# A change to a kernel

A Trainium2 kernel in raw Bass. Each change is traced through the code before it is run; then its result is given, and at the end why.

## The inputs

From the reference program:

~~~python
kernel_name = 'mk_conv_preact_d4_conv_nchw32_r2_b2d618'
~~~

The reference program's inputs, by name, type and shape:

~~~text
x: float32 [4, 32, 256, 256]
L0_conv_weight: float32 [32, 32, 3, 3]
L0_conv_bias: float32 [32]
L1_conv_weights1: float32 [32, 32, 32, 32]
L1_conv_weights2: float32 [32, 32, 32, 32]
L2_conv_conv_w: float32 [32, 32]
L2_conv_conv_b: float32 [32]
L3_conv_conv_w: float32 [1152, 201]
L3_conv_bn_gamma: float32 [1152]
L3_conv_bn_beta: float32 [1152]
L3_conv_bn_mean: float32 [1152]
L3_conv_bn_var: float32 [1152]
~~~

## The kernel

This version passes the check below. Parts that the changes do not touch are left out, as marked.

~~~python
from contextlib import ExitStack
import concourse.bass as bass
from concourse import mybir
ALU = mybir.AluOpType
ACT = mybir.ActivationFunctionType
AX = mybir.AxisListType
F32 = mybir.dt.float32
BF16 = mybir.dt.bfloat16
F32R = mybir.dt.float32r
ds = bass.ds
B, C, H, W = 4, 32, 256, 256
P = 128
HO, WO = H // 2, W // 2
PW = WO + 2
IMG_N = (HO + 2) * PW
MODES = 32
RT = 4
NT = HO // RT
TILE = RT * WO
NPOOL = 5
KW = 52
TAPS3 = 9
FEAT = C * 3
EPS = 1e-5
NCH, CR = 8, 16
CN = CR * WO
L1PE = NT + 8 + 2
NPAIR = NT // 2
RP = 2 * RT
STRIP = (RP + 2) * PW
ARENA = 24064
LINKS = 152
WR_DONE = (1, 0, 4, 6, 2, 3, 5, 7)
WR_DVE = (1, 4, 6)
MIX_ROWS = 20
MAXV = 127.0
MAGIC = 12582912.0
MAX_ROWS = [(0, 0), (0, 2), (2, 0), (2, 2), (1, 0), (1, 2), (0, 1), (2, 1), (1, 1)]
CST = {}
# ... lines 40 to 44 left out
CST_N = _n
def shifts(radius, m, n):
    found = [(d, 2 * d + m - n + radius) for d in (-1, 0, 1)]
    found = [(d, k) for d, k in found if 0 <= k <= 2 * radius]
    return found[0][0], found[0][1], len(found)
def pool_windows(parity):
    return [(i * H // NPOOL - parity + 1) // 2 for i in range(NPOOL)]
def build(nc, x, w0, b0, w2, b2, mixw, w3a, w3b, bn, cst, out):
    with ExitStack() as ctx:
        def sb(name, n, dt=F32):
            return ctx.enter_context(nc.sbuf_tensor(name, [P, n], dt))
        def sem(name):
            return ctx.enter_context(nc.semaphore(name))
# ... lines 58 to 60 left out
        img = sb("img", IMG_N)
        consts = sb("consts", CST_N)
        w0q = sb("w0q", 288, BF16)
        taps0 = sb("taps0", 9 * P, BF16)
        w2r = sb("w2r", P)
        w3h = [sb(f"w3h{k}", 9 * P, F32R) for k in range(2)]
        w3l = [sb(f"w3l{k}", 9 * P, F32R) for k in range(2)]
        bnst = sb("bnst", NT * 6)
        small = sb("small", 160)
        psum = ctx.enter_context(nc.psum_tensor("psum", [P, 8, 512], F32))
        SMALL_BANK = 6
        gn_dram = nc.dram_tensor("gn_dram", (P, IMG_N), F32, kind="Internal").ap()
        mx_dram = nc.dram_tensor("mx_dram", (TAPS3, HO * WO), F32, kind="Internal").ap()
        grid = img[:, :].rearrange("p (r w) -> p r w", w=PW)
        def rows(r, n, c=1, w=WO):
            return grid[:, ds(r, n), c:c + w]
        def tile4(ap):
            return ap.rearrange("p (r w) -> p r w", w=WO)
        def cs(name, p0=0, p1=P):
            return consts[p0:p1, CST[name][0]:CST[name][1]]
        def wk(off, n, p0=0, p1=P):
            return work[p0:p1, off:off + n]
        used = [0]
        def col(n=1):
            used[0] += n
            assert used[0] <= 160
            return small[:, used[0] - n:used[0]]
# ... lines 88 to 95 left out
        zero = sb("zero", 64)
        def wkr(off, n):
            return workr[:, off:off + n]
        xa = [wk(4096 * k, 4096) for k in range(2)]
        junk = [wk(8192 + 2048 * k, 2048).bitcast(BF16) for k in range(2)]
        bnrow = [wk(1152 * k, 1152) for k in range(8)]
        zrow = wk(9216, 1152)
        w3_raw = [wk(12288 + 1152 * k, 1152) for k in range(2)]
        w0f = wk(14592, 288)
        q16 = work[:, 0:IMG_N // 2].bitcast(BF16)
        qgrid = q16.rearrange("p (r w) -> p r w", w=PW)
        ybuf = [wk(8450 + 2048 * k, 2048) for k in range(2)]
# ... lines 108 to 132 left out
        s2_t = wk(11700, 2 * 8 * PW)
        f1_t = wk(13784, 2 * TILE)
        f2_t = wk(14808, 2 * TILE)
        feath = [[wkr(15832 + TILE * (4 * k + f), TILE) for f in range(2)] for k in range(2)]
        featl = [[wkr(15832 + TILE * (4 * k + 2 + f), TILE) for f in range(2)] for k in range(2)]
        pd_t = [wk(19928 + 512 * k, 512) for k in range(6)]
        acc_t = [wk(23000 + 512 * k, 512) for k in range(2)]
        mxt = wk(19928, 512)
        mz = wk(20440, 512)
        s_const, s_fill = sem("s_const"), sem("s_fill")
        s_xa = [sem(f"s_xa{k}") for k in range(2)]
        s_minmax, s_sums = sem("s_minmax"), sem("s_sums")
        s_mom0, s_mom0ps, s_var0, s_root0 = sem("s_mom0"), sem("s_mom0ps"), sem("s_var0"), sem("s_root0")
        s_amax, s_amaxps, s_adiag, s_adps = sem("s_amax"), sem("s_amaxps"), sem("s_adiag"), sem("s_adps")
        s_bnrow, s_bnvar, s_bnroot, s_w3, s_biasrow = (sem("s_bnrow"), sem("s_bnvar"), sem("s_bnroot"),
                                                       sem("s_w3"), sem("s_biasrow"))
# ... lines 149 to 162 left out
        s_gn3, s_gnd = sem("s_gn3"), sem("s_gnd")
        s_mxp, s_mxr, s_mxz, s_mxd = sem("s_mxp"), sem("s_mxr"), sem("s_mxz"), sem("s_mxd")
        s_striph, s_stripl, s_ones = sem("s_striph"), sem("s_stripl"), sem("s_ones")
        s_inr = [sem(f"s_inr{k}") for k in range(2)]
        s_ins, s_inm, s_half, s_fmax, s_hi, s_lo, s_two = (sem("s_ins"), sem("s_inm"), sem("s_half"), sem("s_fmax"),
                                                           sem("s_hi"), sem("s_lo"), sem("s_two"))
        s_y3, s_pd, s_acc = sem("s_y3"), sem("s_pd"), sem("s_acc")
        s_out = [sem(f"s_out{k}") for k in range(2)]
        s_held, s_res, s_ident = sem("s_held"), sem("s_res"), sem("s_ident")
        def hold(eng, s, value):
            eng.wait_ge(s, value)
            eng.sem_inc(s_held, 1)
        V, A, G, T = nc.vector, nc.scalar, nc.gpsimd, nc.tensor
        sbk = psum[:, SMALL_BANK, :]
        class Chain:
            def __init__(self, eng, s, base):
                self.eng, self.s, self.base, self.n = eng, s, base, 0
            def __call__(self, ins):
                self.n += 1
                ins.then_inc(self.s, 1)
                self.eng.wait_ge(self.s, self.base + self.n)
        block = ctx.enter_context(nc.Block())
        @block.sync
        def _(sp):
            for dst, src in ((consts[:, :], cst), (w0f, w0), (b0c, b0), (w2r[:, :], w2), (b2c, b2),
                             (w3_raw[0][0:FEAT + TAPS3, :], w3a), (w3_raw[1][0:FEAT, :], w3b)):
                sp.dma_start(dst, src).then_inc(s_const, 16)
            chunks = x.rearrange("b p (i n) -> p b i n", n=4096)
            sp.sem_inc(s_minmax, 2)
# ... lines 192 to 201 left out
            sp.wait_ge(s_zero, 1)
            sp.dma_start(mx_dram.rearrange("a n -> (a n)").rearrange("(p n) -> p n", p=P), zrow).then_inc(s_mx0, 16)
            sp.wait_ge(s_w3, 1)
            sp.dma_start(w3_raw[0][105:106, :], bnrow[5][96:97, :]).then_inc(s_biasrow, 16)
            sp.wait_ge(s_biasrow, 16)
            sp.wait_ge(s_mx0, 16)
            with sp.Fori(0, B) as b:
                for e in range(NCH):
                    sp.wait_ge(s_res, b * NT + (4 * e + 4))
                    sp.dma_start(rows(1 + CR * e, CR),
                                 x[b, :, CN * e:CN * (e + 1)].rearrange("p (r w) -> p r w", w=WO)
                                 ).then_inc(s_x[e], 16)
                for k in range(2):
                    hold(sp, s_out[k], b * (8 * NT) + 1)
                for k in range(8):
                    if k == 2:
                        hold(sp, s_l1pe, b * L1PE + (NT + 8))
                    if k == 4:
# ... lines 220 to 226 left out
                    for d in range(2):
                        sp.dma_start(mixed2[64 * s:64 * s + 64, 512 * d:512 * d + 512],
                                     mixed[64 * d:64 * d + 64, :]).then_inc(s_dup, 16)
                for e in range(NCH):
                    sp.wait_ge(s_gn3, b * NCH + (e + 1))
                    r0 = 0 if e == 0 else 1 + CR * e
                    r1 = HO + 2 if e == NCH - 1 else 1 + CR * (e + 1)
                    sp.dma_start(gn_dram[:, r0 * PW:r1 * PW], img[:, r0 * PW:r1 * PW]).then_inc(s_gnd, 16)
                byq = gn_dram.rearrange("(q c) n -> c q n", q=4)
                def load_rows(u8):
                    for jj in range(3):
                        m2, off = (0, 1) if jj == 1 else (1, jj // 2)
                        sp.dma_start(
                            s1_t[32 * jj:32 * jj + 32, :].rearrange("p (q n) -> p q n", q=2)[:, :, 0:9 * PW - 2],
                            byq[:, 2 * m2:2 * m2 + 2, ds(u8 * PW + off, 9 * PW - 2)]).then_inc(s_ins, 16)
                    for i in range(3):
                        m1, off = (0, PW) if i == 1 else (1, PW * (i // 2))
                        sp.dma_start(
                            s2_t[32 * i:32 * i + 32, :].rearrange("p (q n) -> p q n", q=2),
                            byq[:, m1:m1 + 3:2, ds(u8 * PW + off, 8 * PW)]).then_inc(s_ins, 16)
                def load_pixels(u8, k):
                    for n in range(4):
                        sp.dma_start(r_t[k][32 * n:32 * n + 32, :].rearrange("p (q n) -> p q n", q=4),
                                     byq[:, :, ds(u8 * PW, 9 * PW)]).then_inc(s_inr[k], 16)
                def load_maxima(u8):
                    sp.dma_start(f1_t[FEAT:FEAT + TAPS3, :], mx_dram[:, ds(u8 * WO, RP * WO)]).then_inc(s_inm, 16)
                def load_next(j, p):
                    u8 = j * (2 * RP) + RP * (p + 1)
                    hold(sp, s_fmax, b * NT + j * 4 + (2 * p + 2))
                    load_rows(u8)
                    hold(sp, s_pd, b * (9 * NT) + j * 36 + (18 * p + 18))
                    load_pixels(u8, (p + 1) % 2)
                    hold(sp, s_hi, b * (2 * NT) + j * 8 + (4 * p + 4))
                    hold(sp, s_lo, b * (2 * NT) + j * 8 + (4 * p + 4))
                    load_maxima(u8)
                hold(sp, s_gnd, b * (16 * NCH) + 16 * NCH)
                load_rows(0)
                load_pixels(0, 0)
                sp.wait_ge(s_mxz, b + 1)
                for n, (i, jj) in enumerate(MAX_ROWS):
                    q, r0, c0 = 2 * (jj != 1) + (i != 1), int(i == 0), int(jj == 0)
                    sp.dma_start(mx_dram[n].rearrange("(r w) -> r w", w=WO)[r0:HO, c0:WO],
                                 mz[0:HO - r0, q * WO:q * WO + WO - c0]).then_inc(s_mxd, 16)
                hold(sp, s_mxd, b * (16 * TAPS3) + 16 * TAPS3)
                sp.wait_ge(s_ones, b + 1)
                load_maxima(0)
                with sp.Fori(0, NPAIR // 2 - 1) as j:
                    load_next(j, 0)
                    load_next(j, 1)
# ... lines 276 to 279 left out
        def _(pe):
            def bank(n):
                return psum[:, n, :]
            def image_row(r):
                return img[:, r * PW + 1:r * PW + 1 + WO]
            pe.sem_inc(s_t0, 2)
            pe.wait_ge(s_const, 16 * 7)
            pe.wait_ge(s_mom0, 1)
            T.matmul(sbk[:, 0:8], cs("group"), st8, start=True, stop=True).then_inc(s_mom0ps, 1)
            pe.wait_ge(s_amax, 1)
            T.transpose(sbk[0:2, 128:256], amax2, cs("ident")).then_inc(s_amaxps, 1)
            pe.wait_ge(s_adiag, 1)
            T.matmul(sbk[:, 256:258], ones_row[0:2, :], adiag[0:2, :], start=True, stop=True).then_inc(s_adps, 1)
            pe.wait_ge(s_biasrow, 16)
            def group_stats(b, g):
                pe.wait_ge(s_gnin, b * 3 + (g + 1))
                T.matmul(sbk[:, 0:2], cs("group"), mv, start=True, stop=True).then_inc(s_gnps, 1)
            with pe.Fori(0, B) as b:
                with pe.Fori(0, NCH) as e:
                    for v in range(4):
                        if v == 0:
                            pe.wait_ge(s_q, b * (NCH + 1) + e + 1)
                        if v == 3:
                            pe.wait_ge(s_q, b * (NCH + 1) + e + 2)
                        pe.wait_ge(s_t0, b * NT + e * 4 + (v + 1))
                        for s in range(9):
                            mm = T.matmul(bank(v % 2), taps0[:, P * s:P * s + P],
                                          qgrid[:, ds(e * CR + (v * RT + s // 3), RT), s % 3:s % 3 + WO],
                                          start=(s == 0), stop=(s == 8))
                        mm.then_inc(s_conv0, 1)
                group_stats(b, 0)
                pe.wait_ge(s_x1, b * NT + (NT + 2))
                for g in range(NT):
                    if g >= 4:
                        pe.wait_ge((s_l1act, s_l1dve)[g % 2], b * 20 + (g // 2 - 1))
                    for r in range(RT):
                        mm = T.transpose(bank(2 + g % 4)[:, P * r:P * r + P], image_row(RT * g + r + 1), cs("ident"))
                    mm.then_inc(s_l1pe, 1)
                dw = cs("dftw").rearrange("p (m f) -> p m f", m=2)
                for g in range(8):
# ... lines 320 to 325 left out
                    for c in range(8):
                        for m2 in range(2):
                            at = (64 * m2 + 32 * m1 + c0 + c) * HO
                            mm = T.matmul(bank(2 + g % 4)[:, 64 * c:64 * c + 64], xt[:, at:at + HO], dw[:, m2, :],
                                          start=(m2 == 0), stop=(m2 == 1))
                    mm.then_inc(s_l1pe, 1)
                pe.wait_ge(s_row, b + 1)
                T.matmul(sbk[:, 64:96], lrow[0:C, 0:128], cs("ident", 0, C)[:, 0:C], start=True, stop=True)
# ... lines 334 to 375 left out
                with pe.Fori(0, NT // 4) as j:
                    for v in range(4):
# ... lines 378 to 382 left out
                        for s in range(9):
                            r0, c0 = (v % 2) * RT + s // 3, s % 3
                            for n, (wt, img_part) in enumerate(((taps2h, hi), (taps2h, lo), (taps2l, hi))):
                                mm = T.matmul(bank(2 + v), wt[:, P * s:P * s + P],
                                              img_part[:, r0:r0 + RT, c0:c0 + WO],
                                              start=(s + n == 0), stop=(s + n == 10))
                        mm.then_inc(s_conv2, 1)
                group_stats(b, 2)
                for g in range(NT):
                    if g % 4 == 0:
                        pe.wait_ge(s_gn3, b * NCH + (g // 4 + 1))
                    if g >= 2:
                        pe.wait_ge(s_mxr, b * NT + (g - 1))
                    for r in range(RT):
                        mm = T.transpose(bank(4 + g % 2)[:, P * r:P * r + P], image_row(RT * g + r + 1), cs("ident"))
                    mm.then_inc(s_mxp, 1)
                pe.wait_ge(s_mxr, b * NT + NT)
                for q in range(4):
                    mm = T.transpose(bank(4)[:, P * q:P * q + P], mxt[:, P * q:P * q + P], cs("ident"))
                mm.then_inc(s_mxp, 1)
                with pe.Fori(0, NT // 2) as j:
                    for k in range(2):
                        pe.wait_ge(s_hi, b * (2 * NT) + j * 4 + (2 * k + 2))
                        pe.wait_ge(s_lo, b * (2 * NT) + j * 4 + (2 * k + 2))
                        for n in range(9):
                            m = 9 * k + n
                            pe.wait_ge(s_pd, b * (9 * NT) + j * 18 + (m + 13))
                            for f, kr in ((0, FEAT + TAPS3 + 1), (1, FEAT)):
                                for i, (wt, ft) in enumerate(((w3h, feath), (w3h, featl), (w3l, feath))):
                                    mm = T.matmul(bank(m % 6), wt[f][0:kr, P * n:P * n + P], ft[k][f][0:kr, :],
                                                  start=(f + i == 0), stop=(f + i == 3))
                            mm.then_inc(s_y3, 1)
        @block.scalar
        def _(act):
            act.sem_inc(s_ident, 1)
            act.sem_inc(s_res, NT)
            with act.Fori(0, B) as b:
                for i in range(4):
                    act.wait_ge(s_xa[i % 2], b * 32 + (16 * (i // 2) + 16))
                    act.wait_ge(s_ident, b * 4 + (i + 1))
                    A.activation(junk[0], xa[i % 2], ACT.Identity, accum_out=sm[:, ds(b * 4 + i, 1)]).then_inc(s_ident, 1)
                    act.wait_ge(s_sums, b * 4 + (i + 2))
                    A.activation(junk[1], xa[i % 2], ACT.Square, accum_out=sq[:, ds(b * 4 + i, 1)]).then_inc(s_sums, 1)
            act.wait_ge(s_var0, 1)
            A.activation(sd0, ve0, ACT.Sqrt).then_inc(s_root0, 1)
            act.wait_ge(s_bnvar, 1)
            A.activation(bnrow[4], bnrow[3], ACT.Sqrt).then_inc(s_bnroot, 1)
            def root(b, g):
                act.wait_ge(s_ve, b * 3 + (g + 1))
                A.activation(sd, ve, ACT.Sqrt).then_inc(s_sd, 1)
            with act.Fori(0, B) as b:
# ... lines 434 to 454 left out
                def clear(r0, r1, half):
                    p0 = 64 * half
                    A.copy(gsp[p0:p0 + 64, r0:r1, 64 - p0:128 - p0],
                           zero[p0:p0 + 64, :].unsqueeze(1).to_broadcast([64, r1 - r0, 64])).then_inc(s_gz, 1)
# ... lines 459 to 465 left out
                for g in range(16):
                    act.wait_ge(s_inv, b * 16 + (g + 1))
                    A.copy(gsp[0:64, :, 0:64].rearrange("p r (m o) -> p o m r", m=2)[:, 2 * g:2 * g + 2, :, :],
                           psum[0:64, 2 + g % 4, :].rearrange("p (o m r) -> p o m r", o=2, m=2)).then_inc(s_inva, 1)
                root(b, 1)
                act.wait_ge(s_fsp, b + 1)
                for h in range(2):
                    A.copy(fbc[:, 400 * h:400 * h + 400], psum[:, 4 + h, 0:400]).then_inc(s_fbc, 1)
                def strip_high(r, k):
                    A.copy(striph[k], img[:, ds(r * PW, STRIP)]).then_inc(s_striph, 1)
                strip_high(0, 0)
                strip_high(RP, 1)
# ... lines 478 to 483 left out
                for e in range(NCH):
                    A.activation(rows(1 + CR * e, CR), rows(1 + CR * e, CR), ACT.Identity, bias=nmr, scale=rstd
                                 ).then_inc(s_gn3, 1)
                act.wait_ge(s_mxp, b * (NT + 1) + (NT + 1))
                A.copy(mz, psum[:, 4, :]).then_inc(s_mxz, 1)
                def high(j, k, free=True):
                    if free:
                        act.wait_ge(s_y3, b * (9 * NT) + j * 18 + (9 * k - 9))
                    for f, (src, kr) in enumerate(((f1_t, FEAT + TAPS3 + 1), (f2_t, FEAT))):
                        act.wait_ge(s_fmax, b * NT + j * 2 + (f + 1))
                        if f == 0:
                            act.wait_ge(s_inm, b * (16 * NPAIR) + j * 16 + 16)
                        A.copy(feath[k][f][0:kr, :], src[0:kr, TILE * k:TILE * k + TILE]).then_inc(s_hi, 1)
                def restore(j, k):
                    act.wait_ge(s_out[k], b * (8 * NT) + j * 16 + 1)
                    A.activation(tile4(acc_t[k]), rows(j * (2 * RT) + (k * RT + 1), RT),
                                 ACT.Identity, bias=mom[:, 0:1], scale=std).then_inc(s_res, 1)
                def store(j, k):
                    act.wait_ge(s_acc, b * (8 * NT) + j * 16 + (8 * k + 16))
                    act.dma_start(out[b, :, ds(j * (2 * TILE) + k * TILE, TILE)], acc_t[k]).then_inc(s_out[k], 16)
                for k in range(2):
                    high(0, k, free=False)
# ... lines 506 to 514 left out
        def _(pool):
            pool.sem_inc(s_acc, 8)
            pool.sem_inc(s_out[0], 1)
            pool.sem_inc(s_out[1], 1)
            G.memset(ones_row[:, :], 1.0).then_inc(s_fill, 1)
            G.memset(zero[:, :], 0.0).then_inc(s_fill, 1)
            G.memset(taps0[:, :], 0.0).then_inc(s_fill, 1)
            G.memset(img[:, :], 0.0).then_inc(s_fill, 1)
            pool.wait_ge(s_minmax, 2 + 16)
            pool.wait_ge(s_sums, 2 + 16)
            G.memset(zrow, 0.0).then_inc(s_zero, 1)
            with pool.Fori(0, B) as b:
                hold(pool, s_spec, b + 1)
                with pool.Fori(0, 2) as j:
                    for k in range(8):
                        if k not in WR_DVE:
                            pool.wait_ge(s_w[k], b * 32 + j * 16 + 16)
                            G.tensor_tensor(wr[k], wr[k], spec, ALU.mult).then_inc(s_prod, 1)
                with pool.Fori(0, NT // 2) as j:
                    for k in range(2):
                        for n in range(1, 9):
                            if n == 1:
                                pool.wait_ge(s_two, b * NT + j * 2 + (k + 1))
                                pool.wait_ge(s_res, b * NT + j * 2 + (NT + k + 1))
                            else:
                                pool.wait_ge(s_pd, b * (9 * NT) + j * 18 + (9 * k + n + 19))
                                pool.wait_ge(s_acc, b * (8 * NT) + j * 16 + (8 * k + n + 7))
                            G.tensor_tensor(acc_t[k], acc_t[k], pd_t[(9 * k + n) % 6], ALU.add).then_inc(s_acc, 1)
        @block.vector
        def _(v):
# ... lines 545 to 548 left out
            with v.Fori(0, B) as b:
                for i in range(4):
                    v.wait_ge(s_xa[i % 2], b * 32 + (16 * (i // 2) + 16))
                    V.tensor_reduce(mx[:, ds(b * 4 + i, 1)], xa[i % 2], AX.X, ALU.max)
                    V.tensor_reduce(mn[:, ds(b * 4 + i, 1)], xa[i % 2], AX.X, ALU.min).then_inc(s_minmax, 1)
            v.wait_ge(s_minmax, 2 + 16)
            v.wait_ge(s_sums, 2 + 16)
            v.wait_ge(s_const, 16 * 7)
            v.wait_ge(s_fill, 4)
            def by_batch(ap):
                return ap.rearrange("p (b i) -> p b i", i=4)
            def rsqrt(link, r, var, root, t):
                link(V.reciprocal(r, root))
                link(V.tensor_tensor(t, r, r, ALU.mult))
                link(V.tensor_tensor(t, t, var, ALU.mult))
                link(V.tensor_scalar(t, t, -0.5, 1.5, ALU.mult, ALU.add))
                link(V.tensor_tensor(r, r, t, ALU.mult))
# ... lines 566 to 568 left out
            pre(V.tensor_reduce(st8[:, 4:8], by_batch(sq), AX.X, ALU.add))
            V.tensor_scalar(st8, st8, 1.0 / (HO * WO), None, ALU.mult).then_inc(s_mom0, 1)
            v.wait_ge(s_mom0ps, 1)
            pre(V.tensor_copy(mu0, sbk[:, 0:4]))
            pre(V.tensor_tensor(ve0, mu0, mu0, ALU.mult))
            pre(V.tensor_tensor(ve0, sbk[:, 4:8], ve0, ALU.subtract))
            V.tensor_scalar(ve0, ve0, 0.0, EPS, ALU.max, ALU.add).then_inc(s_var0, 1)
            v.wait_ge(s_root0, 1)
            rsqrt(pre, rs0, ve0, sd0, a0)
# ... lines 578 to 585 left out
            V.tensor_scalar(adiag[0:2, :], cs("ident", 0, 2)[:, 0:2], tmp1[0:2, :], None, ALU.mult).then_inc(s_adiag, 1)
# ... lines 587 to 598 left out
            def place_taps(taps, radius, one):
                ts = taps.rearrange("p (dy dx n o) -> p dy dx n o", dy=3, dx=3, n=4)
                for m2 in range(2):
                    for m1 in range(2):
                        for n2 in range(2):
                            for n1 in range(2):
                                dy, ky, ny = shifts(radius, m1, n1)
                                dx, kx, nx = shifts(radius, m2, n2)
                                p0 = 64 * m2 + 32 * m1
                                last = one(ts[p0:p0 + 32, dy + 1:dy + 1 + ny, dx + 1:dx + 1 + nx, 2 * n2 + n1, :],
                                           p0, ky, ny, kx, nx)
                return last
# ... lines 611 to 623 left out
            V.scalar_tensor_tensor(out=bnrow[5], in0=bnrow[1], scalar=1.0 / TAPS3, in1=bnrow[7],
                                   op0=ALU.mult, op1=ALU.subtract).then_inc(s_w3, 1)
            v.wait_ge(s_biasrow, 16)
            for f, kr in ((0, n + 1), (1, FEAT)):
                pre(V.tensor_copy(w3h[f][0:kr, :], w3_raw[f][0:kr, :]))
                pre(V.tensor_tensor(w3l[f][0:kr, :], w3_raw[f][0:kr, :], w3h[f][0:kr, :].bitcast(F32), ALU.subtract))
            v.wait_ge(s_mx0, 16)
            with v.Fori(0, B) as b:
                link = Chain(v, s_link, b * LINKS)
                def group_norm(g):
                    link(V.bn_aggr(mv, bnst[:, :]))
                    link(V.tensor_tensor(tmp1, mv[:, 0:1], mv[:, 0:1], ALU.mult))
                    V.tensor_tensor(mv[:, 1:2], mv[:, 1:2], tmp1, ALU.add).then_inc(s_gnin, 1)
                    v.wait_ge(s_gnps, b * 3 + (g + 1))
                    link(V.tensor_copy(mom, sbk[:, 0:2]))
                    link(V.tensor_tensor(tmp1, mom[:, 0:1], mom[:, 0:1], ALU.mult))
                    link(V.tensor_tensor(ve, mom[:, 1:2], tmp1, ALU.subtract))
                    V.tensor_scalar(ve, ve, 0.0, EPS, ALU.max, ALU.add).then_inc(s_ve, 1)
                    v.wait_ge(s_sd, b * 3 + (g + 1))
                    rsqrt(link, rstd, ve, sd, tmp1)
                def stats(r, t):
                    link_n = bnst[:, ds(t * 6, 6)] if not isinstance(t, int) else bnst[:, 6 * t:6 * t + 6]
                    return V.bn_stats(link_n, rows(r, RT))
                V.tensor_copy(ab[:, 0:1], a0[:, ds(b, 1)])
                V.tensor_copy(ab[:, 1:2], o0[:, ds(b, 1)]).then_inc(s_ab, 1)
                V.memset(qgrid[:, 0:HO + 2:HO + 1, :], 0.0)
                V.memset(qgrid[:, 1:HO + 1, 0:PW:PW - 1], 0.0)
# ... lines 651 to 785 left out
                def strip_low(r, k, u):
                    v.wait_ge(s_striph, b * (NT // 2) + u + 1)
                    V.tensor_tensor(stripl[k], img[:, ds(r * PW, STRIP)], striph[k].bitcast(F32), ALU.subtract
                                    ).then_inc(s_stripl, 1)
# ... lines 790 to 809 left out
                link(V.tensor_tensor(nmr, mom[:, 0:1], rstd, ALU.mult))
                V.tensor_scalar(nmr, nmr, -1.0, None, ALU.mult).then_inc(s_rstd, 1)
                mx_rq = mxt.rearrange("p (q r) -> p r q", q=4)
                with v.Fori(0, NT // 2) as j:
                    for k in range(2):
                        v.wait_ge(s_mxp, b * (NT + 1) + j * 2 + (k + 1))
                        V.tensor_reduce(mx_rq[:, ds(j * (2 * RT) + k * RT, RT), :],
                                        psum[:, 4 + k, :].rearrange("p (r q c) -> p r q c", r=RT, q=4), AX.X, ALU.max
                                        ).then_inc(s_mxr, 1)
                V.memset(f1_t[96:128, :], 1.0).then_inc(s_ones, 1)
                s1 = s1_t.rearrange("p (m r w) -> p m r w", m=2, w=PW)
                s2 = s2_t.rearrange("p (m r w) -> p m r w", m=2, w=PW)
                f1, f2 = tile4(f1_t[0:FEAT, :]), tile4(f2_t[0:FEAT, :])
                def maxima(j, p, step):
                    base = b * NT + j * 4 + 2 * p
                    if step == 0:
                        v.wait_ge(s_ins, b * (96 * NPAIR) + j * 192 + (96 * p + 96))
                        V.tensor_tensor(f1, s1[0:FEAT, 1, 0:RP, 0:WO], s1[0:FEAT, 0, 1:RP + 1, 0:WO], ALU.max
                                        ).then_inc(s_half, 1)
                    if step == 1:
                        V.tensor_tensor(f2, s2[0:FEAT, 1, :, 0:WO], s2[0:FEAT, 0, :, 1:WO + 1], ALU.max
                                        ).then_inc(s_half, 1)
                    if step == 2:
                        v.wait_ge(s_half, base + 1)
                        V.tensor_tensor(f1, f1, s1[0:FEAT, 1, 1:RP + 1, 0:WO], ALU.max).then_inc(s_fmax, 1)
                    if step == 3:
                        v.wait_ge(s_half, base + 2)
                        V.tensor_tensor(f2, f2, s2[0:FEAT, 1, :, 1:WO + 1], ALU.max).then_inc(s_fmax, 1)
                def low(j, p, k, f):
                    kr = (FEAT + TAPS3 + 1, FEAT)[f]
                    v.wait_ge(s_hi, b * (2 * NT) + j * 8 + (4 * p + 2 * k + f + 1))
                    V.tensor_tensor(featl[k][f][0:kr, :], (f1_t, f2_t)[f][0:kr, TILE * k:TILE * k + TILE],
                                    feath[k][f][0:kr, :].bitcast(F32), ALU.subtract).then_inc(s_lo, 1)
                def pair(j, p, more=True):
                    rv = r_t[p].rearrange("p (q r w) -> p q r w", q=4, w=PW)
                    v.wait_ge(s_inr[p], b * (32 * NPAIR) + j * 64 + 64)
                    for m in range(18):
                        k, n = divmod(m, 9)
                        i, jj = divmod(n, 3)
                        q, y0, x0 = 2 * (jj != 1) + (i != 1), int(i > 0) + RT * k, int(jj > 0)
                        v.wait_ge(s_y3, b * (9 * NT) + j * 36 + (18 * p + m + 1))
                        k6, n6 = divmod(m - 6, 9)
                        if n6 == 0:
                            v.wait_ge(s_two, b * NT + j * 4 + (2 * p + k6 + 1))
                        else:
                            v.wait_ge(s_acc, b * (8 * NT) + j * 32 + (16 * p + 8 * k6 + n6 + 8))
                        V.scalar_tensor_tensor(
                            out=tile4(pd_t[m % 6]), in0=tile4(psum[:, m % 6, :]), scalar=0.0,
                            in1=rv[:, q, y0:y0 + RT, x0:x0 + WO], op0=ALU.max, op1=ALU.mult).then_inc(s_pd, 1)
                        if n == 2:
                            v.wait_ge(s_pd, b * (9 * NT) + j * 36 + (18 * p + 9 * k + 20))
                            two = pd_t[(9 * k + 1) % 6]
                            V.tensor_tensor(two, pd_t[(9 * k) % 6], two, ALU.add).then_inc(s_two, 1)
                        if m in (0, 1):
                            low(j, p, 1, m)
                        if more and m in (3, 4, 5, 6):
                            if m == 3:
                                v.wait_ge(s_lo, b * (2 * NT) + j * 8 + (4 * p + 4))
                            maxima(j, p + 1, m - 3)
                        if more and m in (10, 12):
                            low(j, p + 1, 0, m // 2 - 5)
                for step in range(4):
                    maxima(0, 0, step)
                for f in range(2):
                    low(0, 0, 0, f)
                with v.Fori(0, NPAIR // 2 - 1) as j:
# ... lines 876 to 881 left out
def _tables():
    import numpy as np
    t = np.zeros((P, CST_N), np.float64)
    def put(name, a):
        t[0:a.shape[0], CST[name][0]:CST[name][1]] = a
# ... lines 887 to 902 left out
    put("phase", np.concatenate([np.tile(even, (64, 1)), np.tile(odd, (64, 1))]))
# ... lines 904 to 906 left out
    put("idftw", np.tile(np.concatenate([np.cos(a), np.sin(a)]), (2, 1)))
# ... lines 908 to 931 left out
def kernel(x, L0_conv_weight, L0_conv_bias, L1_conv_weights1, L1_conv_weights2, L2_conv_conv_w, L2_conv_conv_b,
# ... lines 933 to 936 left out
    def tiled(a, n):
        return np.tile(np.asarray(a), n)
    xj = np.asarray(x).reshape(B, C, HO, 2, WO, 2).transpose(0, 5, 3, 1, 2, 4).reshape(B, P, HO * WO)
    w0 = np.tile(np.asarray(L0_conv_weight).transpose(1, 2, 3, 0).reshape(C, 9 * C), (4, 1))
    w2 = np.tile(np.asarray(L2_conv_conv_w).transpose(1, 0), (4, 4))
    b0 = np.tile(np.asarray(L0_conv_bias).reshape(C, 1), (4, 1))
    b2 = np.tile(np.asarray(L2_conv_conv_b).reshape(C, 1), (4, 1))
    mw = np.concatenate([np.asarray(L1_conv_weights1), np.asarray(L1_conv_weights2)], 2)
    mw = mw.reshape(C, 2, 16, 2 * MODES, MODES).transpose(1, 3, 2, 0, 4).reshape(P, 16 * C * MODES)
    def columns(a):
        return a.reshape(a.shape[0], C, TAPS3, 2, 2).transpose(0, 2, 4, 3, 1).reshape(a.shape[0], -1)
# ... lines 948 to 952 left out
    ins = {"x": xj, "w0": w0, "b0": b0, "w2": w2, "b2": b2, "mixw": mw, "w3a": w3[rows_a], "w3b": w3[rows_b],
           "bn": bn, "cst": _tables()}
    nc = bacc.Bacc("TRN2", target_bir_lowering=False, num_devices=1)
    arrays, args = {}, []
    for name, a in ins.items():
        a = np.ascontiguousarray(a)
        arrays[f"in_{name}"] = a
        args.append(nc.dram_tensor(f"in_{name}", a.shape, mybir.dt.from_np(a.dtype), kind="ExternalInput").ap())
    args.append(nc.dram_tensor("out_x", (B, P, HO * WO), F32, kind="ExternalOutput").ap())
# ... lines 962 to 965 left out
~~~

## The check

Each version is built for the chip and then run in the instruction-level simulator with its race detector on. The run must end, and the outputs must be finite and agree with the reference within bounds. A version can fail by a data race, a semaphore race, a deadlock, NaN or inf, wrong values, a read of memory that it has not written, or a refusal by the build. The simulator fills memory that was never written with NaN and refuses most reads of bytes that still belong to an earlier tile.

## Change 1, to the kernel above

~~~diff
--- before.py
+++ after.py
@@ -63,14 +63,13 @@
         w0q = sb("w0q", 288, BF16)
         taps0 = sb("taps0", 9 * P, BF16)
         w2r = sb("w2r", P)
-        w3h = [sb(f"w3h{k}", 9 * P, F32R) for k in range(2)]
-        w3l = [sb(f"w3l{k}", 9 * P, F32R) for k in range(2)]
+        w5 = [sb(f"w5_{n}", 9 * P, F32R) for n in range(5)]
         bnst = sb("bnst", NT * 6)
         small = sb("small", 160)
         psum = ctx.enter_context(nc.psum_tensor("psum", [P, 8, 512], F32))
         SMALL_BANK = 6
         gn_dram = nc.dram_tensor("gn_dram", (P, IMG_N), F32, kind="Internal").ap()
-        mx_dram = nc.dram_tensor("mx_dram", (TAPS3, HO * WO), F32, kind="Internal").ap()
+        mx_dram = nc.dram_tensor("mx_dram", (3 * TAPS3, HO * WO), F32, kind="Internal").ap()
         grid = img[:, :].rearrange("p (r w) -> p r w", w=PW)
         def rows(r, n, c=1, w=WO):
             return grid[:, ds(r, n), c:c + w]
@@ -99,9 +98,11 @@
         xa = [wk(4096 * k, 4096) for k in range(2)]
         junk = [wk(8192 + 2048 * k, 2048).bitcast(BF16) for k in range(2)]
         bnrow = [wk(1152 * k, 1152) for k in range(8)]
-        zrow = wk(9216, 1152)
-        w3_raw = [wk(12288 + 1152 * k, 1152) for k in range(2)]
-        w0f = wk(14592, 288)
+        zrow = wk(9216, 3 * 1152)
+        w3_raw = [wk(16384 + 1152 * k, 1152) for k in range(2)]
+        w0f = wk(18688, 288)
+        w3_hi = [wkr(18976 + 1152 * k, 1152) for k in range(2)]
+        w3_lo = [wkr(21280 + 1152 * k, 1152) for k in range(2)]
         q16 = work[:, 0:IMG_N // 2].bitcast(BF16)
         qgrid = q16.rearrange("p (r w) -> p r w", w=PW)
         ybuf = [wk(8450 + 2048 * k, 2048) for k in range(2)]
@@ -133,12 +134,11 @@
         s2_t = wk(11700, 2 * 8 * PW)
         f1_t = wk(13784, 2 * TILE)
         f2_t = wk(14808, 2 * TILE)
-        feath = [[wkr(15832 + TILE * (4 * k + f), TILE) for f in range(2)] for k in range(2)]
-        featl = [[wkr(15832 + TILE * (4 * k + 2 + f), TILE) for f in range(2)] for k in range(2)]
+        xh, xl, yl, zh = ([wkr(15832 + TILE * (4 * k + n), TILE) for k in range(2)] for n in range(4))
         pd_t = [wk(19928 + 512 * k, 512) for k in range(6)]
         acc_t = [wk(23000 + 512 * k, 512) for k in range(2)]
         mxt = wk(19928, 512)
-        mz = wk(20440, 512)
+        mz = wkr(20440, 3 * 512)
         s_const, s_fill = sem("s_const"), sem("s_fill")
         s_xa = [sem(f"s_xa{k}") for k in range(2)]
         s_minmax, s_sums = sem("s_minmax"), sem("s_sums")
@@ -164,7 +164,9 @@
         s_mxp, s_mxr, s_mxz, s_mxd = sem("s_mxp"), sem("s_mxr"), sem("s_mxz"), sem("s_mxd")
         s_striph, s_stripl, s_ones = sem("s_striph"), sem("s_stripl"), sem("s_ones")
         s_inr = [sem(f"s_inr{k}") for k in range(2)]
-        s_ins, s_inm, s_half, s_fmax, s_hi, s_lo, s_two = (sem("s_ins"), sem("s_inm"), sem("s_half"), sem("s_fmax"),
+        s_odd = [sem(f"s_odd{k}") for k in range(2)]
+        s_w5, s_parts, s_gn0, s_mxl = sem("s_w5"), sem("s_parts"), sem("s_gn0"), sem("s_mxl")
+        s_ins, s_half, s_fmax, s_hi, s_lo, s_two = (sem("s_ins"), sem("s_half"), sem("s_fmax"),
                                                            sem("s_hi"), sem("s_lo"), sem("s_two"))
         s_y3, s_pd, s_acc = sem("s_y3"), sem("s_pd"), sem("s_acc")
         s_out = [sem(f"s_out{k}") for k in range(2)]
@@ -203,8 +205,22 @@
             sp.dma_start(mx_dram.rearrange("a n -> (a n)").rearrange("(p n) -> p n", p=P), zrow).then_inc(s_mx0, 16)
             sp.wait_ge(s_w3, 1)
             sp.dma_start(w3_raw[0][105:106, :], bnrow[5][96:97, :]).then_inc(s_biasrow, 16)
-            sp.wait_ge(s_biasrow, 16)
             sp.wait_ge(s_mx0, 16)
+            def assemble():
+                hi, lo = w3_hi, w3_lo
+                for n, p0, src, r0, r1 in (
+                        (0, 0, hi[0], 0, 96), (0, 96, hi[1], 0, 32),
+                        (1, 0, lo[0], 0, 96), (1, 96, lo[1], 0, 32),
+                        (2, 0, hi[0], 0, 96), (2, 96, lo[1], 32, 64),
+                        (3, 0, hi[1], 0, 96), (3, 96, lo[1], 64, 96),
+                        (4, 32, hi[1], 32, 96),
+                        (4, 96, hi[0], 96, 105), (4, 105, hi[0], 96, 105),
+                        (4, 114, lo[0], 96, 105),
+                        (4, 123, hi[0], 105, 106), (4, 124, lo[0], 105, 106)):
+                    sp.dma_start(w5[n][p0:p0 + r1 - r0, :].bitcast(F32), src[r0:r1, :].bitcast(F32)
+                                 ).then_inc(s_w5, 16)
+            sp.wait_ge(s_parts, 1)
+            assemble()
             with sp.Fori(0, B) as b:
                 for e in range(NCH):
                     sp.wait_ge(s_res, b * NT + (4 * e + 4))
@@ -213,6 +229,7 @@
                                  ).then_inc(s_x[e], 16)
                 for k in range(2):
                     hold(sp, s_out[k], b * (8 * NT) + 1)
+                sp.wait_ge(s_w5, 16 * 14)
                 for k in range(8):
                     if k == 2:
                         hold(sp, s_l1pe, b * L1PE + (NT + 8))
@@ -227,11 +244,6 @@
                     for d in range(2):
                         sp.dma_start(mixed2[64 * s:64 * s + 64, 512 * d:512 * d + 512],
                                      mixed[64 * d:64 * d + 64, :]).then_inc(s_dup, 16)
-                for e in range(NCH):
-                    sp.wait_ge(s_gn3, b * NCH + (e + 1))
-                    r0 = 0 if e == 0 else 1 + CR * e
-                    r1 = HO + 2 if e == NCH - 1 else 1 + CR * (e + 1)
-                    sp.dma_start(gn_dram[:, r0 * PW:r1 * PW], img[:, r0 * PW:r1 * PW]).then_inc(s_gnd, 16)
                 byq = gn_dram.rearrange("(q c) n -> c q n", q=4)
                 def load_rows(u8):
                     for jj in range(3):
@@ -248,28 +260,41 @@
                     for n in range(4):
                         sp.dma_start(r_t[k][32 * n:32 * n + 32, :].rearrange("p (q n) -> p q n", q=4),
                                      byq[:, :, ds(u8 * PW, 9 * PW)]).then_inc(s_inr[k], 16)
-                def load_maxima(u8):
-                    sp.dma_start(f1_t[FEAT:FEAT + TAPS3, :], mx_dram[:, ds(u8 * WO, RP * WO)]).then_inc(s_inm, 16)
+                def load_maxima(t4, k):
+                    sp.dma_start(zh[k][96:96 + 3 * TAPS3, :].bitcast(F32), mx_dram[:, ds(t4 * WO, TILE)]
+                                 ).then_inc(s_odd[k], 16)
                 def load_next(j, p):
                     u8 = j * (2 * RP) + RP * (p + 1)
                     hold(sp, s_fmax, b * NT + j * 4 + (2 * p + 2))
                     load_rows(u8)
                     hold(sp, s_pd, b * (9 * NT) + j * 36 + (18 * p + 18))
                     load_pixels(u8, (p + 1) % 2)
-                    hold(sp, s_hi, b * (2 * NT) + j * 8 + (4 * p + 4))
-                    hold(sp, s_lo, b * (2 * NT) + j * 8 + (4 * p + 4))
-                    load_maxima(u8)
-                hold(sp, s_gnd, b * (16 * NCH) + 16 * NCH)
-                load_rows(0)
+                    for k in range(2):
+                        hold(sp, s_y3, b * (9 * NT) + j * 36 + (18 * p + 9 * k + 9))
+                        load_maxima(u8 + RT * k, k)
+                for e in range(NCH):
+                    sp.wait_ge(s_gn3, b * NCH + (e + 1))
+                    r0 = 0 if e == 0 else 1 + CR * e
+                    r1 = HO + 2 if e == NCH - 1 else 1 + CR * (e + 1)
+                    sp.dma_start(gn_dram[:, r0 * PW:r1 * PW], img[:, r0 * PW:r1 * PW]
+                                 ).then_inc(s_gn0 if e == 0 else s_gnd, 16)
+                    if e == 3:
+                        hold(sp, s_gn0, b * 16 + 16)
+                        load_rows(0)
                 load_pixels(0, 0)
-                sp.wait_ge(s_mxz, b + 1)
+                sp.wait_ge(s_mxz, b * 2 + 2)
+                sp.wait_ge(s_mxl, b + 1)
+                planes = mx_dram.rearrange("(v n) (r w) -> n r v w", n=TAPS3, w=WO)
                 for n, (i, jj) in enumerate(MAX_ROWS):
                     q, r0, c0 = 2 * (jj != 1) + (i != 1), int(i == 0), int(jj == 0)
-                    sp.dma_start(mx_dram[n].rearrange("(r w) -> r w", w=WO)[r0:HO, c0:WO],
-                                 mz[0:HO - r0, q * WO:q * WO + WO - c0]).then_inc(s_mxd, 16)
+                    sp.dma_start(planes[n, r0:HO, :, c0:WO],
+                                 mz.bitcast(F32).rearrange("p (v q w) -> p v q w", v=3, q=4)[0:HO - r0, :, q, 0:WO - c0]
+                                 ).then_inc(s_mxd, 16)
+                hold(sp, s_ones, b * 2 + 2)
                 hold(sp, s_mxd, b * (16 * TAPS3) + 16 * TAPS3)
-                sp.wait_ge(s_ones, b + 1)
-                load_maxima(0)
+                for k in range(2):
+                    load_maxima(RT * k, k)
+                hold(sp, s_gnd, b * (16 * (NCH - 1)) + 16 * (NCH - 1))
                 with sp.Fori(0, NPAIR // 2 - 1) as j:
                     load_next(j, 0)
                     load_next(j, 1)
@@ -309,6 +334,7 @@
                         mm.then_inc(s_conv0, 1)
                 group_stats(b, 0)
                 pe.wait_ge(s_x1, b * NT + (NT + 2))
+                pe.wait_ge(s_w5, 16 * 14)
                 for g in range(NT):
                     if g >= 4:
                         pe.wait_ge((s_l1act, s_l1dve)[g % 2], b * 20 + (g // 2 - 1))
@@ -391,26 +417,26 @@
                 for g in range(NT):
                     if g % 4 == 0:
                         pe.wait_ge(s_gn3, b * NCH + (g // 4 + 1))
-                    if g >= 2:
-                        pe.wait_ge(s_mxr, b * NT + (g - 1))
+                    if g >= 4:
+                        pe.wait_ge(s_mxr, b * NT + (g - 3))
                     for r in range(RT):
-                        mm = T.transpose(bank(4 + g % 2)[:, P * r:P * r + P], image_row(RT * g + r + 1), cs("ident"))
+                        mm = T.transpose(bank(2 + g % 4)[:, P * r:P * r + P], image_row(RT * g + r + 1), cs("ident"))
                     mm.then_inc(s_mxp, 1)
                 pe.wait_ge(s_mxr, b * NT + NT)
                 for q in range(4):
-                    mm = T.transpose(bank(4)[:, P * q:P * q + P], mxt[:, P * q:P * q + P], cs("ident"))
+                    mm = T.transpose(bank(0)[:, P * q:P * q + P], mxt[:, P * q:P * q + P], cs("ident"))
                 mm.then_inc(s_mxp, 1)
                 with pe.Fori(0, NT // 2) as j:
                     for k in range(2):
-                        pe.wait_ge(s_hi, b * (2 * NT) + j * 4 + (2 * k + 2))
+                        pe.wait_ge(s_hi, b * (5 * NT) + j * 10 + (5 * k + 5))
                         pe.wait_ge(s_lo, b * (2 * NT) + j * 4 + (2 * k + 2))
+                        pe.wait_ge(s_odd[k], b * (8 * NT) + j * 16 + 16)
                         for n in range(9):
                             m = 9 * k + n
                             pe.wait_ge(s_pd, b * (9 * NT) + j * 18 + (m + 13))
-                            for f, kr in ((0, FEAT + TAPS3 + 1), (1, FEAT)):
-                                for i, (wt, ft) in enumerate(((w3h, feath), (w3h, featl), (w3l, feath))):
-                                    mm = T.matmul(bank(m % 6), wt[f][0:kr, P * n:P * n + P], ft[k][f][0:kr, :],
-                                                  start=(f + i == 0), stop=(f + i == 3))
+                            for i, (ft, kr) in enumerate(((xh, P), (xh, P), (xl, P), (yl, P), (zh, 125))):
+                                mm = T.matmul(bank(m % 6), w5[i][0:kr, P * n:P * n + P], ft[k][0:kr, :],
+                                              start=(i == 0), stop=(i == 4))
                             mm.then_inc(s_y3, 1)
         @block.scalar
         def _(act):
@@ -485,15 +511,16 @@
                     A.activation(rows(1 + CR * e, CR), rows(1 + CR * e, CR), ACT.Identity, bias=nmr, scale=rstd
                                  ).then_inc(s_gn3, 1)
                 act.wait_ge(s_mxp, b * (NT + 1) + (NT + 1))
-                A.copy(mz, psum[:, 4, :]).then_inc(s_mxz, 1)
+                A.copy(mz[:, 0:512], psum[:, 0, :]).then_inc(s_mxz, 1)
+                A.copy(mz[:, 1024:1536], psum[:, 0, :]).then_inc(s_mxz, 1)
                 def high(j, k, free=True):
                     if free:
                         act.wait_ge(s_y3, b * (9 * NT) + j * 18 + (9 * k - 9))
-                    for f, (src, kr) in enumerate(((f1_t, FEAT + TAPS3 + 1), (f2_t, FEAT))):
-                        act.wait_ge(s_fmax, b * NT + j * 2 + (f + 1))
-                        if f == 0:
-                            act.wait_ge(s_inm, b * (16 * NPAIR) + j * 16 + 16)
-                        A.copy(feath[k][f][0:kr, :], src[0:kr, TILE * k:TILE * k + TILE]).then_inc(s_hi, 1)
+                    act.wait_ge(s_fmax, b * NT + j * 2 + 2)
+                    at = slice(TILE * k, TILE * k + TILE)
+                    for dst, p0, src, r0, r1 in ((xh, 0, f1_t, 0, 96), (zh, 0, f2_t, 0, 96), (xh, 96, f2_t, 0, 32),
+                                                 (xl, 96, f2_t, 32, 64), (yl, 96, f2_t, 64, 96)):
+                        A.copy(dst[k][p0:p0 + r1 - r0, :], src[r0:r1, at]).then_inc(s_hi, 1)
                 def restore(j, k):
                     act.wait_ge(s_out[k], b * (8 * NT) + j * 16 + 1)
                     A.activation(tile4(acc_t[k]), rows(j * (2 * RT) + (k * RT + 1), RT),
@@ -518,6 +545,7 @@
             pool.sem_inc(s_out[1], 1)
             G.memset(ones_row[:, :], 1.0).then_inc(s_fill, 1)
             G.memset(zero[:, :], 0.0).then_inc(s_fill, 1)
+            G.memset(w5[4][0:32, :], 0.0).then_inc(s_fill, 1)
             G.memset(taps0[:, :], 0.0).then_inc(s_fill, 1)
             G.memset(img[:, :], 0.0).then_inc(s_fill, 1)
             pool.wait_ge(s_minmax, 2 + 16)
@@ -554,7 +582,7 @@
             v.wait_ge(s_minmax, 2 + 16)
             v.wait_ge(s_sums, 2 + 16)
             v.wait_ge(s_const, 16 * 7)
-            v.wait_ge(s_fill, 4)
+            v.wait_ge(s_fill, 5)
             def by_batch(ap):
                 return ap.rearrange("p (b i) -> p b i", i=4)
             def rsqrt(link, r, var, root, t):
@@ -625,8 +653,10 @@
                                    op0=ALU.mult, op1=ALU.subtract).then_inc(s_w3, 1)
             v.wait_ge(s_biasrow, 16)
             for f, kr in ((0, n + 1), (1, FEAT)):
-                pre(V.tensor_copy(w3h[f][0:kr, :], w3_raw[f][0:kr, :]))
-                pre(V.tensor_tensor(w3l[f][0:kr, :], w3_raw[f][0:kr, :], w3h[f][0:kr, :].bitcast(F32), ALU.subtract))
+                pre(V.tensor_copy(w3_hi[f][0:kr, :], w3_raw[f][0:kr, :]))
+                ins = V.tensor_tensor(w3_lo[f][0:kr, :], w3_raw[f][0:kr, :], w3_hi[f][0:kr, :].bitcast(F32), ALU.subtract)
+            ins.then_inc(s_parts, 1)
+            v.wait_ge(s_parts, 1)
             v.wait_ge(s_mx0, 16)
             with v.Fori(0, B) as b:
                 link = Chain(v, s_link, b * LINKS)
@@ -810,13 +840,14 @@
                 link(V.tensor_tensor(nmr, mom[:, 0:1], rstd, ALU.mult))
                 V.tensor_scalar(nmr, nmr, -1.0, None, ALU.mult).then_inc(s_rstd, 1)
                 mx_rq = mxt.rearrange("p (q r) -> p r q", q=4)
-                with v.Fori(0, NT // 2) as j:
-                    for k in range(2):
-                        v.wait_ge(s_mxp, b * (NT + 1) + j * 2 + (k + 1))
-                        V.tensor_reduce(mx_rq[:, ds(j * (2 * RT) + k * RT, RT), :],
-                                        psum[:, 4 + k, :].rearrange("p (r q c) -> p r q c", r=RT, q=4), AX.X, ALU.max
+                with v.Fori(0, NT // 4) as j:
+                    for k in range(4):
+                        v.wait_ge(s_mxp, b * (NT + 1) + j * 4 + (k + 1))
+                        V.tensor_reduce(mx_rq[:, ds(j * (4 * RT) + k * RT, RT), :],
+                                        psum[:, 2 + k, :].rearrange("p (r q c) -> p r q c", r=RT, q=4), AX.X, ALU.max
                                         ).then_inc(s_mxr, 1)
-                V.memset(f1_t[96:128, :], 1.0).then_inc(s_ones, 1)
+                for k in range(2):
+                    V.memset(zh[k][96:128, :], 1.0).then_inc(s_ones, 1)
                 s1 = s1_t.rearrange("p (m r w) -> p m r w", m=2, w=PW)
                 s2 = s2_t.rearrange("p (m r w) -> p m r w", m=2, w=PW)
                 f1, f2 = tile4(f1_t[0:FEAT, :]), tile4(f2_t[0:FEAT, :])
@@ -836,10 +867,10 @@
                         v.wait_ge(s_half, base + 2)
                         V.tensor_tensor(f2, f2, s2[0:FEAT, 1, :, 1:WO + 1], ALU.max).then_inc(s_fmax, 1)
                 def low(j, p, k, f):
-                    kr = (FEAT + TAPS3 + 1, FEAT)[f]
-                    v.wait_ge(s_hi, b * (2 * NT) + j * 8 + (4 * p + 2 * k + f + 1))
-                    V.tensor_tensor(featl[k][f][0:kr, :], (f1_t, f2_t)[f][0:kr, TILE * k:TILE * k + TILE],
-                                    feath[k][f][0:kr, :].bitcast(F32), ALU.subtract).then_inc(s_lo, 1)
+                    low_, high_, src = ((xl, xh, f1_t), (yl, zh, f2_t))[f]
+                    v.wait_ge(s_hi, b * (5 * NT) + j * 20 + (10 * p + 5 * k + f + 1))
+                    V.tensor_tensor(low_[k][0:FEAT, :], src[0:FEAT, TILE * k:TILE * k + TILE],
+                                    high_[k][0:FEAT, :].bitcast(F32), ALU.subtract).then_inc(s_lo, 1)
                 def pair(j, p, more=True):
                     rv = r_t[p].rearrange("p (q r w) -> p q r w", q=4, w=PW)
                     v.wait_ge(s_inr[p], b * (32 * NPAIR) + j * 64 + 64)
@@ -865,11 +896,17 @@
                         if more and m in (3, 4, 5, 6):
                             if m == 3:
                                 v.wait_ge(s_lo, b * (2 * NT) + j * 8 + (4 * p + 4))
+                                v.wait_ge(s_hi, b * (5 * NT) + j * 20 + (10 * p + 10))
                             maxima(j, p + 1, m - 3)
                         if more and m in (10, 12):
                             low(j, p + 1, 0, m // 2 - 5)
-                for step in range(4):
-                    maxima(0, 0, step)
+                maxima(0, 0, 0)
+                maxima(0, 0, 1)
+                v.wait_ge(s_mxz, b * 2 + 1)
+                V.tensor_tensor(mz[:, 512:1024], psum[:, 0, :], mz[:, 0:512].bitcast(F32), ALU.subtract
+                                ).then_inc(s_mxl, 1)
+                maxima(0, 0, 2)
+                maxima(0, 0, 3)
                 for f in range(2):
                     low(0, 0, 0, f)
                 with v.Fori(0, NPAIR // 2 - 1) as j:
~~~

### Trace

1. Hunks in order.
 - SBUF: w3h/w3l (4 tensors) become w5 (5 tensors); mx_dram goes from 9 to 27 planes.
 - Arena: zrow triples, w3_raw and w0f move, w3_hi/w3_lo are new. The feature tiles become xh, xl, yl, zh, and mz grows to 1536.
 - Semaphores: s_odd, s_w5, s_parts, s_gn0, s_mxl in; s_inm out.
 - sync: assemble() with 14 DMAs, the gn_dram store loop moved, load_rows(0) at e == 3, maxima loaded per tile.
 - tensor: transposes rotate over banks 2-5, mxt goes to bank 0, five matmuls per tap.
 - scalar: two mz copies, five copies per tile.
 - gpsimd: one more memset.
 - vector: s_fill 5, s_parts, reductions over four banks, memsets of zh, mz low part, new low().

2. Space. The new tensor adds 1152*4 = 4608 bytes. Visible tensors: img 67600, w0q 576, taps0 2304, w2r 512, w5 23040, bnst 768, small 640, zero 256. With 24064*4 = 96256 for an arena of ARENA words, the sum is 191952. The Trainium skill's SBUF page gives about 208 KiB usable, so about 21,000 bytes remain for consts and ones_row. CST_N is not printed.

3. Preamble arena. zrow is 9216..12672, w3_raw 16384..18688, w0f 18688..18976, w3_hi to 21280, w3_lo to 23584, under 24064. xa and junk end at 12288, bnrow at 9216. zrow overlaps junk, but its memset follows `pool.wait_ge(s_minmax, 2 + 16)` and the s_sums wait. 128*3456 = 442368 = 27*16384, so the zero fill covers mx_dram exactly.

4. Can batch 0 overwrite w3_hi/w3_lo while assemble reads them? qgrid and ybuf end at 12546. Weight loads sit behind `sp.wait_ge(s_w5, 16 * 14)`, and the first layer-1 transposes behind the same wait on the tensor queue, which holds back their evacuations. The DMA count is 2+2+2+2+6 = 14, or 224. Buffers at the left-out names cannot be examined. zrow against ybuf closes with `v.wait_ge(s_mx0, 16)`.

5. s_parts. The f = 0 subtraction has no increment; only the f = 1 one has. VectorE is strict FIFO, and `pre(V.tensor_copy(w3_hi[1]...))` waits on a later instruction of the same queue before the last subtraction. The bias row is landed because the vector queue waited on s_biasrow. Removing the sync queue's own wait loses nothing: s_parts comes after it.

6. w5 rows written. Tensors 0 to 3 get 96+32 rows each. Tensor 4: 0..31 by the memset, 32..95, 96..104, 105..113, 114..122, 123, 124. That is 125 rows, and kr is 125. The memset is ordered by `v.wait_ge(s_fill, 5)` before s_parts, hence before s_w5. The DMAs bitcast both sides to F32, so none casts; the bytes come from F32R outputs.

7. Algebra.
 - xh = f1 hi, f2 hi[0:32]. Against w5[0] it gives hi*hi, against w5[1] lo weights * hi.
 - xl = f1 lo, f2 hi[32:64]. w5[2] = hi0, lo1[32:64].
 - yl = f2 lo, f2 hi[64:96]. w5[3] = hi1, lo1[64:96].
 - zh = f2 hi and w5[4] has zeros for 0:32 (already counted through xh), then hi1[32:96].
 - Rows 96..122 are maxima hi, lo, hi against hi0, hi0, lo0; rows 123 and 124 are ones against bias hi and lo.
 Every product of the old three-term split appears once.

8. Do the planes match? mz holds hi at 0, lo at 512, hi at 1024; `planes` orders v as the outer factor, so mx_dram rows 0-8 hi, 9-17 lo, 18-26 hi. load_maxima writes 27 partitions from 96, leaving 123..127 at 1.0. `hold(sp, s_ones, b * 2 + 2)` orders the memsets first. Copies start at partitions 0, 32, 64 or 96, and the shifted ones cover 32 rows.

9. s_hi: five per tile, 160 per batch = 5*NT. Tile (j=0,k=0) needs 5; (j=7,k=1) needs 80; (15,1) needs 160. low waits for f+1, and copies 1 and 2 are xh and zh, exactly the highs it reads. Overwriting f1/f2 waits for s_lo and the added s_hi of j*20+10p+10, because the last three copies have no low part. high(j,k) waits for s_y3 of 18j+9k-9, the end of tile (j-1,k), covering xl and yl too.

10. s_odd[k]: 16 DMAs of 16 per batch = 256 = 8*NT. In load_next the reload of zh[k] waits for y3 of 18p+9k+9, the end of the tile in use. Does this cycle? The y3 of the current pair needs only maxima already issued, and the hold on s_pd reaches back to the preceding pair. Pixels and rows of the next pair are issued before the y3 holds, so maxima(j, p+1) inside pair(p) can run. No cycle appears.

11. Early load_rows(0). It reads at most gn_dram rows 0..8; chunk 0 stores rows 0..16, with s_gn0 fully waited. load_pixels(0,0) reads the same rows. Chunks 1 to 7 give 112, held before the loop, so later reads and the next batch's overwrite of img follow it. All eight chunks are issued before `load_pixels(0, 0)` and the DMAs of the maxima planes.

12. Banks 2-5: g = 4 waits for s_mxr 1, g = 31 for 28; the vector loop reads bank 2+k in order, 8*4 = 32 reductions. Bank 0 gets the mxt transposes after s_mxr reaches NT. The first pooling matmul into bank 0 waits for s_odd, which follows s_mxd, s_mxz 2 and s_mxl. pd_t overlaps mz, and its first write follows s_y3, so it is behind s_mxd too.

13. Can the two engines meet in bank 0? The scalar queue copies it twice; the vector subtraction waits only for `s_mxz, b * 2 + 1`, the first copy. Nothing orders the second copy's read against the vector read. The PSUM page warns that even two reads collide on the same bank and quadrant. No value is at stake in a read pair, so it is a conflict only if the accesses overlap in time.

14. Timing after the last reduction. Scalar path: four transposes, then two copies of about 0.6 µs each, near 2 µs. Vector path: two memsets of 512 (about 1.1 µs), then maxima steps 0 and 1 of 1024 elements with two SBUF fp32 inputs (about 2.4 µs), near 3.5 µs. If rows arrive late, the vector read is later still. Overlap is not expected, though it is unguarded.

15. Operands of the low part: one PSUM input and one SBUF input on VectorE, F32R output in SBUF; legal. The slice 512:1024 is disjoint from the scalar queue's 1024:1536.

16. Weighing. Counts, row maps and reuse waits agree. The riskiest new access is the vector read of bank 0 beside the second scalar copy: for its data, `v.wait_ge(s_mxz, b * 2 + 1)` closes it; for the bank, only the two maxima steps before it keep it apart. If a failure comes, a bank conflict there is the likeliest. The forecast is a pass.

Verdict before the run: it passes the check (chance of passing: 73 in 100).

### Result

The version was refused by the build.

~~~text
AssertionError: memset: ap has dtype dt.float32r, which MEMSET cannot write (the compiler back end fails NEFF generation with NCC_IXCG864, an ISA check); memset a float32 bitcast of the access pattern instead, ap.bitcast(dt.float32), which fills it with the constant's float32 bits (a float32r matmul truncates the low 12 mantissa bits of whatever the tile holds)
  line 999, in kernel: build(nc, *args)
  line 541, in build: @block.gpsimd
  line 548, in _: G.memset(w5[4][0:32, :], 0.0).then_inc(s_fill, 1)
~~~

## Trying a fix

The message says that MEMSET cannot write an access pattern of dtype float32r and names `G.memset(w5[4][0:32, :], 0.0)` in the gpsimd block. The change created `w5` with `F32R` and added this memset for the 32 rows of `w5[4]` that no assembling DMA fills. The build stops at this line, so later blocks were not reached. The change also moved the ones from `f1_t`, cut by `wk`, to `zh`, cut by `wkr` from `workr`. The definition of `workr` is left out; the `.bitcast(F32)` on its slices makes it likely F32R, so `V.memset(zh[k][96:128, :], 1.0)` likely has the same slip. Both rows must keep their constants for the matmuls, so each memset has to write a float32 view of the same bytes. Changing the tiles' dtype would instead alter the matmul operands.

~~~diff
--- before.py
+++ after.py
@@ -546,5 +546,5 @@
             G.memset(ones_row[:, :], 1.0).then_inc(s_fill, 1)
             G.memset(zero[:, :], 0.0).then_inc(s_fill, 1)
-            G.memset(w5[4][0:32, :], 0.0).then_inc(s_fill, 1)
+            G.memset(w5[4][0:32, :].bitcast(F32), 0.0).then_inc(s_fill, 1)
             G.memset(taps0[:, :], 0.0).then_inc(s_fill, 1)
             G.memset(img[:, :], 0.0).then_inc(s_fill, 1)
@@ -848,5 +848,5 @@
                                         ).then_inc(s_mxr, 1)
                 for k in range(2):
-                    V.memset(zh[k][96:128, :], 1.0).then_inc(s_ones, 1)
+                    V.memset(zh[k][96:128, :].bitcast(F32), 1.0).then_inc(s_ones, 1)
                 s1 = s1_t.rearrange("p (m r w) -> p m r w", m=2, w=PW)
                 s2 = s2_t.rearrange("p (m r w) -> p m r w", m=2, w=PW)
~~~

Both memsets now name float32, and 0.0 and 1.0 have zero low 12 mantissa bits, so a float32r matmul keeps them exact. Addresses, counts and waits stay as they were. The remaining risk is a fault that the refusal hid: left-out arena buffers over `w3_hi` and `w3_lo`, the space total, or the second scalar copy of bank 0 beside the vector read. A pass is more likely than not. Chance of passing: 77 in 100.

The patched version failed with a data race.

~~~text
PsumBankConflict: PSUM bank conflict (core 0): DVE READ(psum) and the earlier Activation READ(psum) both use PSUM bank 0, partitions 0-31, and nothing orders them: the earlier instruction is Activation instruction #145 and engine DVE is only synchronized with Activation instructions through #144. Two engines may not access one 2048-byte PSUM bank within the same 32-partition quadrant at the same time, reads included and whether or not their bytes overlap (here partitions 0-127 on Activation and 0-127 on DVE): the bank is one single-ported RAM per partition and the hardware does not arbitrate. On trn2 the NEFF runs to completion and NRT reports TRAINIUM_NC_ERROR_TYPE_PSUM_COLLISION (NRT_EXEC_COMPLETED_WITH_ERR, code 1004), a colliding read can return corrupted data and a colliding Activation or DVE write is mostly dropped; measured for every pairing of a PE write, an Activation read or write and a DVE read or write in one block, clean across quadrants and across banks. Order the two with a semaphore wait, or put them on different banks. (neuron-cc's scheduler fences such pairs, in a p
~~~

### A second try, on top of the first

The memset refusal is gone: the build passes and the run reaches a fault that it hid. The message sets a DVE read of PSUM bank 0 against Activation instruction #145, with DVE synchronized only through #144. The change makes the scalar queue copy `psum[:, 0, :]` twice, each with an increment of `s_mxz`, while the vector subtraction into `mz[:, 512:1024]` waits for `b * 2 + 1`, the first copy alone. Step 13 of the trace found this gap. The likely reading is #144 as the first copy and #145 as the second. Both reads cover partitions 0-127 of bank 0, so the repair must order them. Waiting for `b * 2 + 2`, the full count of the batch and the one the sync queue already uses, puts the vector read after both copies. Moving data to another bank would need further transposes.

~~~diff
--- before.py
+++ after.py
@@ -903,5 +903,5 @@
                 maxima(0, 0, 0)
                 maxima(0, 0, 1)
-                v.wait_ge(s_mxz, b * 2 + 1)
+                v.wait_ge(s_mxz, b * 2 + 2)
                 V.tensor_tensor(mz[:, 512:1024], psum[:, 0, :], mz[:, 0:512].bitcast(F32), ALU.subtract
                                 ).then_inc(s_mxl, 1)
~~~

Each batch raises `s_mxz` by exactly two, so the new count is reached, and it orders both Activation reads before the DVE read. The second copy needs nothing from the vector queue after the transposes, so no cycle forms. The tensor queue reuses bank 0 only behind `s_odd`, which follows `s_mxl`. What remains is a later race in the new waits or left-out buffers; a pass is likelier than not. Chance of passing: 80 in 100.

The patched version passed the check.

The run confirms, in the simulator and not on a chip, that the repairs pass together. The last wait cures the bank conflict; it gives up only overlap of the second copy with the vector read. That copy could instead take `mz[:, 0:512]` after the first. The `zh` hunk rests on a guess at `workr` and was not tested alone. Correction to "the 32 rows of `w5[4]` that no assembling DMA fills": rows 125 to 127 are unfilled too, but `kr` 125 leaves them unread.

## Why change 1 failed

A slice keeps its tensor's dtype, and the builder's assertion refuses a MEMSET whose output is float32r and names a float32 bitcast as the way to write it. Before the change, the corresponding memset of ones wrote `f1_t`, a plain `wk` view, and the `w3h` and `w3l` tensors were never memset in the printed lines.

The runs showed a second fault. Two engines may not access one PSUM bank in the same quadrant at once, two reads included. Before the change, the scalar copy into `mz` was the one printed read of the results of the final transposes of the maxima, so no other engine's read of them needed an order. The added vector read needed an order against both scalar copies.

On a chip. The build refuses this version, so no program exists and nothing reaches a chip.

The trace in hindsight. Step 6 failed. It quoted the row coverage "0..31 by the memset" and noted that the DMAs bitcast both sides to F32, but assumed that the memset could write `w5[4]` in its declared dtype. Step 8 did the same for `zh`: it checked the order and the value 1.0 of the fill, not its dtype. Step 15 checked operand legality only for the new subtraction.

Step 13 found the missing order in bank 0 but said that no value is at stake in a read pair, whereas the Trainium skill's PSUM page says that colliding reads mostly return wrong data. Step 14 then set the missing order aside by estimated durations, which order nothing. Step 16 named this conflict as the likeliest failure and still forecast a pass. Once the memsets were mended, the check reported it, and the patched version, which waits for both scalar copies, passed.

To carry over. When a change moves a memset onto a tensor or view declared float32r, check the dtype of the memset's output operand at each such call, since the builder refuses float32r there and takes the fill through a float32 bitcast. When a change adds a second engine's read of a PSUM bank, order it by a semaphore, before or after, against every access of the first engine to the same bank and quadrant, reads included, and never by estimated times.
